# Moving the per-group scatter one-hots of the message layers from GpSimd to VectorE in bf16 with a ScalarE widening copy, with new semaphores and two new arena buffers

A Trainium2 kernel in raw Bass, reviewed for correctness before it was run.

## The reference

~~~python
import numpy as np
import jax
import jax.numpy as jnp
def _softmax(x, axis=-1):
    return jax.nn.softmax(x, axis=axis)
def _gelu(x):
    return jax.nn.gelu(x, approximate=True)
def _silu(x):
    return jax.nn.silu(x)
def _sigmoid(x):
    return jax.nn.sigmoid(x)
def _layernorm(x, axis=-1, eps=1e-05):
    m = jnp.mean(x, axis=axis, keepdims=True)
    v = jnp.var(x, axis=axis, keepdims=True)
    return (x - m) / jnp.sqrt(v + eps)
def _scatter_add(tgt, idx, src, axis=0):
    return tgt.at[idx].add(src)
def _segment_sum(src, seg, n):
    return jax.ops.segment_sum(src, seg, n)
kernel_name = 'mk_gnn_resnorm_d2_gnn_r32_5ad580'
def setup_inputs(seed: int=0):
    np.random.seed(seed)
    _w = jnp.asarray
    def _rec_inputs():
        import jax
        import jax.numpy as jnp
        _gk = jax.random.key(seed)
        x = -0.0005121 + 1.001 * jax.random.normal(jax.random.fold_in(_gk, 1), (3125, 64), jnp.float32)
        src = jax.random.randint(jax.random.fold_in(_gk, 2), (100000,), 0, 3125, jnp.int32)
        dst = jnp.minimum((3125 * jax.random.uniform(jax.random.fold_in(_gk, 3), (100000,)) ** 2.0).astype(jnp.int32), 99999)
        _o = jnp.argsort(dst, stable=True)
        src = src[_o]
        dst = dst[_o]
        edge_attr_16 = 0.000254156 + 0.999948 * jax.random.normal(jax.random.fold_in(_gk, 11), (100000, 16), jnp.float32)
        edge_type_4 = jax.random.randint(jax.random.fold_in(_gk, 13), (100000,), 0, 4, jnp.int32)
        return (x, src, dst, edge_attr_16, edge_type_4)
    x, src, dst, edge_attr_16, edge_type_4 = _rec_inputs()
    def _L0_gnn_setup():
        import jax, jax.numpy as jnp
        import numpy as np
        N_NODES = 50000
        N_EDGES = 25000
        HID = 64
        EDGE_DIM = 16
        MSG_STEPS = 3
        def _mlp(x, W1, b1, W2, b2):
            h = jax.nn.silu(x @ W1 + b1)
            return h @ W2 + b2
        key = jax.random.key(seed)
        ks = jax.random.split(key, 12)
        s_in = lambda fan_in: 1.0 / np.sqrt(fan_in)
        node_state = jax.random.normal(ks[0], (N_NODES, HID), dtype=jnp.float32)
        edge_index = jax.random.randint(ks[1], (2, N_EDGES), 0, N_NODES, dtype=jnp.int64)
        edge_attr = jax.random.normal(ks[2], (N_EDGES, EDGE_DIM), dtype=jnp.float32)
        W1e = jax.random.normal(ks[3], (2 * HID + EDGE_DIM, HID), dtype=jnp.float32) * s_in(2 * HID + EDGE_DIM)
        b1e = jnp.zeros((HID,), dtype=jnp.float32)
        W2e = jax.random.normal(ks[4], (HID, HID), dtype=jnp.float32) * s_in(HID)
        b2e = jnp.zeros((HID,), dtype=jnp.float32)
        W1n = jax.random.normal(ks[5], (2 * HID, HID), dtype=jnp.float32) * s_in(2 * HID)
        b1n = jnp.zeros((HID,), dtype=jnp.float32)
        W2n = jax.random.normal(ks[6], (HID, HID), dtype=jnp.float32) * s_in(HID)
        b2n = jnp.zeros((HID,), dtype=jnp.float32)
        return {'node_state': node_state, 'edge_index': edge_index, 'edge_attr': edge_attr, 'W1e': W1e, 'b1e': b1e, 'W2e': W2e, 'b2e': b2e, 'W1n': W1n, 'b1n': b1n, 'W2n': W2n, 'b2n': b2n}
    _L0_gnn_all = _L0_gnn_setup()
    _L0_gnn_in = {k: v for k, v in _L0_gnn_all.items() if k in ('W1e', 'b1e', 'W2e', 'b2e', 'W1n', 'b1n', 'W2n', 'b2n')}
    del _L0_gnn_all
    def _L1_gnn_setup():
        import jax, jax.numpy as jnp
        import numpy as np
        N_NODES = 3125
        N_EDGES = 50000
        IN_CH = 64
        HID_CH = 64
        OUT_CH = 64
        NUM_REL = 4
        def _rgcn_layer(x, W, root, b, src, dst, edge_type, n_nodes):
            R = W.shape[0]
            seg = edge_type * n_nodes + dst
            msgs = x[src]
            agg = jax.ops.segment_sum(msgs, seg, num_segments=R * n_nodes)
            cnt = jax.ops.segment_sum(jnp.ones(seg.shape, x.dtype), seg, num_segments=R * n_nodes)
            agg = (agg / jnp.maximum(cnt, 1.0)[:, None]).reshape(R, n_nodes, -1)
            return x @ root + b + jnp.einsum('rni,rio->no', agg, W)
        key = jax.random.key(seed)
        ks = jax.random.split(key, 12)
        def lin(k, shape, fan_in):
            return jax.random.normal(k, shape, dtype=jnp.float32) * (1.0 / np.sqrt(fan_in))
        x = jax.random.normal(ks[0], (N_NODES, IN_CH), dtype=jnp.float32)
        edge_index = jax.random.randint(ks[1], (2, N_EDGES), 0, N_NODES, dtype=jnp.int64)
        edge_type = jax.random.randint(ks[2], (N_EDGES,), 0, NUM_REL, dtype=jnp.int64)
        return {'x': x, 'W0': lin(ks[3], (NUM_REL, IN_CH, HID_CH), IN_CH), 'root0': lin(ks[4], (IN_CH, HID_CH), IN_CH), 'b0': jnp.zeros((HID_CH,), jnp.float32), 'W1': lin(ks[5], (NUM_REL, HID_CH, HID_CH), HID_CH), 'root1': lin(ks[6], (HID_CH, HID_CH), HID_CH), 'b1': jnp.zeros((HID_CH,), jnp.float32), 'W2': lin(ks[7], (NUM_REL, HID_CH, OUT_CH), HID_CH), 'root2': lin(ks[8], (HID_CH, OUT_CH), HID_CH), 'b2': jnp.zeros((OUT_CH,), jnp.float32), 'edge_index': edge_index, 'edge_type': edge_type}
    _L1_gnn_all = _L1_gnn_setup()
    _L1_gnn_in = {k: v for k, v in _L1_gnn_all.items() if k in ('W0', 'root0', 'b0', 'W1', 'root1', 'b1', 'W2', 'root2', 'b2')}
    del _L1_gnn_all
    return {'x': x, 'src': src, 'dst': dst, 'edge_attr_16': edge_attr_16, 'edge_type_4': edge_type_4, 'L0_gnn_W1e': _L0_gnn_in['W1e'], 'L0_gnn_b1e': _L0_gnn_in['b1e'], 'L0_gnn_W2e': _L0_gnn_in['W2e'], 'L0_gnn_b2e': _L0_gnn_in['b2e'], 'L0_gnn_W1n': _L0_gnn_in['W1n'], 'L0_gnn_b1n': _L0_gnn_in['b1n'], 'L0_gnn_W2n': _L0_gnn_in['W2n'], 'L0_gnn_b2n': _L0_gnn_in['b2n'], 'L1_gnn_W0': _L1_gnn_in['W0'], 'L1_gnn_root0': _L1_gnn_in['root0'], 'L1_gnn_b0': _L1_gnn_in['b0'], 'L1_gnn_W1': _L1_gnn_in['W1'], 'L1_gnn_root1': _L1_gnn_in['root1'], 'L1_gnn_b1': _L1_gnn_in['b1'], 'L1_gnn_W2': _L1_gnn_in['W2'], 'L1_gnn_root2': _L1_gnn_in['root2'], 'L1_gnn_b2': _L1_gnn_in['b2']}
def reference(x, src, dst, edge_attr_16, edge_type_4, L0_gnn_W1e, L0_gnn_b1e, L0_gnn_W2e, L0_gnn_b2e, L0_gnn_W1n, L0_gnn_b1n, L0_gnn_W2n, L0_gnn_b2n, L1_gnn_W0, L1_gnn_root0, L1_gnn_b0, L1_gnn_W1, L1_gnn_root1, L1_gnn_b1, L1_gnn_W2, L1_gnn_root2, L1_gnn_b2):
    import jax
    import jax.numpy as jnp
    def _L0_gnn_ref(node_state, edge_index, edge_attr, W1e, b1e, W2e, b2e, W1n, b1n, W2n, b2n):
        import jax, jax.numpy as jnp
        import numpy as np
        N_NODES = 50000
        N_EDGES = 25000
        HID = 64
        EDGE_DIM = 16
        MSG_STEPS = 3
        def _mlp(x, W1, b1, W2, b2):
            h = jax.nn.silu(x @ W1 + b1)
            return h @ W2 + b2
        src, dst = (edge_index[0], edge_index[1])
        n = node_state.shape[0]
        deg = jax.ops.segment_sum(jnp.ones((dst.shape[0],), node_state.dtype), dst, num_segments=n)
        deg = jnp.maximum(deg, 1.0)[:, None]
        h = node_state
        for _ in range(MSG_STEPS):
            msg_in = jnp.concatenate([h[src], h[dst], edge_attr], axis=1)
            msg = _mlp(msg_in, W1e, b1e, W2e, b2e)
            agg = jax.ops.segment_sum(msg, dst, num_segments=n) / deg
            h = h + _mlp(jnp.concatenate([h, agg], axis=1), W1n, b1n, W2n, b2n)
        return h
    def _L1_gnn_ref(x, W0, root0, b0, W1, root1, b1, W2, root2, b2, edge_index, edge_type):
        import jax, jax.numpy as jnp
        import numpy as np
        N_NODES = 3125
        N_EDGES = 50000
        IN_CH = 64
        HID_CH = 64
        OUT_CH = 64
        NUM_REL = 4
        def _rgcn_layer(x, W, root, b, src, dst, edge_type, n_nodes):
            R = W.shape[0]
            seg = edge_type * n_nodes + dst
            msgs = x[src]
            agg = jax.ops.segment_sum(msgs, seg, num_segments=R * n_nodes)
            cnt = jax.ops.segment_sum(jnp.ones(seg.shape, x.dtype), seg, num_segments=R * n_nodes)
            agg = (agg / jnp.maximum(cnt, 1.0)[:, None]).reshape(R, n_nodes, -1)
            return x @ root + b + jnp.einsum('rni,rio->no', agg, W)
        src, dst = (edge_index[0], edge_index[1])
        n = x.shape[0]
        h = jax.nn.relu(_rgcn_layer(x, W0, root0, b0, src, dst, edge_type, n))
        h = jax.nn.relu(_rgcn_layer(h, W1, root1, b1, src, dst, edge_type, n))
        return _rgcn_layer(h, W2, root2, b2, src, dst, edge_type, n)
    edge_index = jnp.stack([src, dst])
    x = _layernorm(x + _L0_gnn_ref(x, edge_index, edge_attr_16, L0_gnn_W1e, L0_gnn_b1e, L0_gnn_W2e, L0_gnn_b2e, L0_gnn_W1n, L0_gnn_b1n, L0_gnn_W2n, L0_gnn_b2n), axis=-1)
    x = _layernorm(x + _L1_gnn_ref(x, L1_gnn_W0, L1_gnn_root0, L1_gnn_b0, L1_gnn_W1, L1_gnn_root1, L1_gnn_b1, L1_gnn_W2, L1_gnn_root2, L1_gnn_b2, edge_index, edge_type_4), axis=-1)
    return x
_drawn_inputs = setup_inputs
def setup_inputs(seed=0):
    import zlib
    import numpy as np
    out = dict(_drawn_inputs(seed))
    spreads = {'L0_gnn_b1e': (0.0, 0.1),
     'L0_gnn_b2e': (0.0, 0.1),
     'L0_gnn_b1n': (0.0, 0.1),
     'L0_gnn_b2n': (0.0, 0.1),
     'L1_gnn_b0': (0.0, 0.1),
     'L1_gnn_b1': (0.0, 0.1),
     'L1_gnn_b2': (0.0, 0.1)}
    factors = {'edge_attr_16': 3.5}
    for name, (base, spread) in spreads.items():
        noise = np.random.default_rng([zlib.crc32(name.encode()), seed]).standard_normal(out[name].shape)
        drawn = base * np.exp(spread * noise) if base else spread * noise
        out[name] = jnp.asarray(drawn.astype(out[name].dtype))
    for name, factor in factors.items():
        out[name] = (out[name] * factor).astype(out[name].dtype)
    return out
~~~

## The kernel before

This version passed the check below.

Parts that the change does not touch are left out, as marked.

~~~python
from contextlib import ExitStack
import concourse.bass as bass
from concourse import mybir
ALU = mybir.AluOpType
ACT = mybir.ActivationFunctionType
X_AXIS = mybir.AxisListType.X
F32 = mybir.dt.float32
BF16 = mybir.dt.bfloat16
I32 = mybir.dt.int32
U32 = mybir.dt.uint32
I16 = mybir.dt.int16
P = 128
HID = 64
EPS = 1e-5
GT = 8
REC = HID + 4
SRCLOC, PLACE, TYPE, PT = HID, HID + 1, HID + 2, HID + 3
PER_BANK = 512 // REC
SPAN = 2
K3 = 3 * HID
ROWW = 2 * K3
def gnn_kernel(nc, x, src, dst, edge_attr, edge_type, W1e, b1e, W2e, b2e, W1n, b1n, W2n, b2n,
               rel_w, rel_root, rel_b, out):
    N = x.shape[0]
    E, ED = edge_attr.shape
    R = rel_w[0].shape[0]
    NB = -(-N // P)
    NP = NB * P
    LAST = N - (NB - 1) * P
    EP = 125
    EC = E // EP
    EG = EC // GT
    NS = -(-NB // SPAN)
    KEYS = NB * NS
    NG = -(-((E + KEYS * (P - 1)) // P + NB * (GT - 1)) // GT)
    NG += -NG % 4
    NT = NG * GT
    QUADS = NG // 4
    TP = NT // P
    GP = NG // 2
    BANKS = -(-NB // PER_BANK)
    CH = -(-NB // 4)
    ROOTS = -(-NB // 8)
    LAYERS = 3
    HC = 32
    CHUNKS = EC // HC
    assert EP * EC == E and EG % 2 == 0 and GT * ED == P and R == 4 and NT % P == 0 and GP <= P and EC % HC == 0
    recs = nc.dram_tensor("recs", [NT * P, REC], F32, kind="Internal").ap()
    ends_d = nc.dram_tensor("ends_d", [1, KEYS], F32, kind="Internal").ap()
    rows_d = nc.dram_tensor("rows_d", [2, NT, P], BF16, kind="Internal").ap()
# ... lines 51 to 54 left out
    with ExitStack() as ctx:
        def sb(name, shape, dt=F32):
            return ctx.enter_context(nc.sbuf_tensor(name, shape, dt))
        def ps(name, shape, dt=F32):
            return ctx.enter_context(nc.psum_tensor(name, shape, dt))
        def sem(name):
            return ctx.enter_context(nc.semaphore(name))
# ... lines 62 to 106 left out
        WORDS = 27200
# ... lines 108 to 133 left out
        for s in range(2):
            t, at = carve(at, GT * NS // 2, BF16, EP)
            s_hot.append(t.rearrange("p (e k) -> p e k", k=NS))
        bt_b, at = carve(at, GT * P // 2, BF16, NB)
        bt_b = bt_b.rearrange("k (j e) -> k j e", e=P)
# ... lines 139 to 148 left out
        for s in range(2):
            t, at = carve(at, GT, I32, EP)
            addr_out.append(t)
            t, at = carve(at, GT * REC, F32, EP)
            rec_out.append(t.rearrange("p (j w) -> p j w", w=REC))
            t, at = carve(at, P, F32, EP)
            ea.append(t)
            t, at = carve(at, P, F32, P)
            ea_t.append(t)
        no_edge, at = carve(at, GT * REC)
        no_edge = no_edge.rearrange("p (j w) -> p j w", w=REC)
# ... lines 160 to 166 left out
        at = 0
        row_in, rec_in, ohT, oh, z, msg = [], [], [], [], [], []
        for s in range(4):
            t, at = carve(at, GT * P, BF16)
            row_in.append(t.rearrange("p (m e) -> p m e", m=2))
        for s in range(2):
            t, at = carve(at, 3 * GT * P // 2, BF16)
            ohT.append(t.rearrange("p (m e) -> p m e", m=3))
        loops_at = at
        for s in range(4):
            t, at = carve(at, GT * REC)
            rec_in.append(t.rearrange("p (j w) -> p j w", w=REC))
        for s in range(2):
            t, at = carve(at, GT * P)
            oh.append(t.rearrange("p (j n) -> p j n", n=P))
        for s in range(2):
            t, at = carve(at, GT * HID)
            z.append(t.rearrange("p (j f) -> p j f", f=HID))
        for s in range(2):
            t, at = carve(at, GT * REC)
            msg.append(t.rearrange("p (j w) -> p j w", w=REC))
        mean_t, at = carve(at, NP, F32, HID + 1)
        hidden, at = carve(at, NP, F32, HID)
        mean_n, at = carve(at, NB * (HID + 1))
        mean_n = mean_n.rearrange("p (b w) -> p b w", b=NB)
        rows_sb, at = carve(at, TP * P, BF16)
        rows_sb = rows_sb.rearrange("q (m c p) -> q m c p", m=2, p=P)
        at = loops_at
        oh4, gb, part_sum, agg_t = [], [], [], []
        for s in range(2):
            t, at = carve(at, GT * R * P // 2, BF16)
            oh4.append(t.rearrange("p (j w) -> p j w", j=GT))
        for s in range(2):
            t, at = carve(at, GT * K3 // 2, BF16)
            gb.append(t.rearrange("p (j w) -> p j w", j=GT))
        for s in range(2):
            t, at = carve(at, R * HID)
            part_sum.append(t)
        acc, at = carve(at, NB * R * HID)
        for s in range(2):
            t, at = carve(at, GT * P)
            agg_t.append(t.rearrange("p (b m n) -> p b m n", b=4, m=2))
        tiles_i = sb("tiles_i", [NB, NS], I32)
        tiles_f = sb("tiles_f", [NB, NS])
# ... lines 211 to 271 left out
        meta_loaded = [sem(f"meta_loaded{s}") for s in range(4)]
        meta_kept = sem("meta_kept")
        rows_turned = sem("rows_turned")
        rows_cast = sem("rows_cast")
# ... lines 276 to 302 left out
        rel_mm = sem("rel_mm")
        rel_out = sem("rel_out")
        layer_out = sem("layer_out")
        stored = sem("stored")
        rec_loaded = [sem(f"rec_loaded{s}") for s in range(4)]
        rows_loaded = [sem(f"rows_loaded{s}") for s in range(4)]
        ohT_made = sem("ohT_made")
        gathered = sem("gathered")
        gat_read = sem("gat_read")
        z_ready = sem("z_ready")
        msg_ready = sem("msg_ready")
        oh_made = sem("oh_made")
        oh_go = sem("oh_go")
        summed = sem("summed")
        acc_read = sem("acc_read")
        added = sem("added")
        PRE = 4
        def done(n):
            return n + 1 + PRE
        def group_loop(eng, body):
            body(0, 0)
            with eng.Fori(0, QUADS - 1) as i:
                for u in range(1, 5):
                    body(4 * i + u, u)
            for g in range(NG - 3, NG):
                body(g, g % 4)
        def uses(l, g, u):
            if isinstance(g, int):
                return QUADS * l + g // 4 + 1
            return None
        def nth_use(l, i, u):
            return 16 * (QUADS * l + i + u // 4 + 1)
        def ring_loop(eng, body):
            body(0, 0, 0)
            with eng.Fori(0, QUADS - 1) as i:
                for u in range(1, 5):
                    body(4 * i + u, u, i)
            for g in range(NG - 3, NG):
                body(g, g % 4, g // 4)
        block = ctx.enter_context(nc.Block())
        @block.sync
        def _(sp):
# ... lines 345 to 359 left out
            sp.dma_start(ends_b, ends_d.to_broadcast([P, KEYS])).then_inc(ends_in, 16)
            with sp.Fori(1, EG // 2) as i:
                for s in range(2):
                    load_attr(2 * i + s, s)
# ... lines 364 to 366 left out
            for s in range(2):
                sp.wait_ge(rec_stored[s], 16 * GT * (EG // 2))
            with sp.Fori(0, QUADS) as i:
                for u in range(4):
                    sp.wait_ge(meta_kept, done(4 * i + u - 4))
                    sp.dma_start(rec_in[u].rearrange("p j w -> p (j w)"),
                                 recs_by_group[:, bass.ds(4 * i + u, 1), :].rearrange("p a w -> p (a w)")
                                 ).then_inc(meta_loaded[u], 16)
            sp.wait_ge(rows_cast, TP // 2)
            for m in range(2):
                sp.dma_start(rows_d[m].rearrange("(c q) p -> q c p", q=P), rows_sb[:, m, :, :]
                             ).then_inc(rows_stored, 16)
            sp.wait_ge(meta_kept, done(NG - 1))
            sp.wait_ge(rows_stored, 32)
            for l in range(2 * LAYERS):
                with sp.Fori(0, QUADS) as i:
                    for u in range(4):
                        n = l * NG + 4 * i + u
                        sp.wait_ge(ohT_made, done(n - 4))
                        m = 2 if l < LAYERS else 1
                        sp.dma_start(row_in[u][:, 0:m, :],
                                     rows_by_group[0:m, bass.ds(4 * i + u, 1), :].rearrange("m a e -> a m e")
                                     .to_broadcast([P, m, GT * P])).then_inc(rows_loaded[u], 16)
                        if l < LAYERS:
                            sp.wait_ge(z_ready, done(n - 4))
                            sp.wait_ge(oh_made, done(n - 4))
                            sp.dma_start(rec_in[u].rearrange("p j w -> p (j w)"),
                                         recs_by_group[:, bass.ds(4 * i + u, 1), :].rearrange("p a w -> p (a w)")
                                         ).then_inc(rec_loaded[u], 16)
            sp.wait_ge(normed, 2)
            sp.dma_start(out[0:(NB - 1) * P, :].rearrange("(b p) f -> p b f", p=P),
                         hn[:, 0:NB - 1, :]).then_inc(stored, 16)
            sp.dma_start(out[(NB - 1) * P:N, :], hn[0:LAST, NB - 1, :]).then_inc(stored, 16)
            sp.wait_ge(stored, 32)
        @block.gpsimd
        def _(pool):
            pool.memset(ident[:], 0.0).then_inc(pool_step, 1)
            pool.memset(ones[:], 1.0).then_inc(pool_step, 1)
            pool.iota(iota_i[:], [[1, 512]], base=0, channel_multiplier=0).then_inc(consts_made, 1)
            pool.iota(lane_i[:], [[P, 2]], base=0, channel_multiplier=1).then_inc(consts_made, 1)
            pool.iota(tile_i[:], [[1, TP]], base=0, channel_multiplier=TP).then_inc(consts_made, 1)
            pool.iota(gtile_i[:], [[GT, 2]], base=0, channel_multiplier=2 * GT).then_inc(consts_made, 1)
            pool.wait_ge(pool_step, 2)
            pool.affine_select(out=ident[:], in_=ident[:], compare_op=ALU.not_equal, fill=1.0,
                               base=0, pattern=[[-1, P]], channel_multiplier=1).then_inc(consts_made, 1)
            pool.affine_select(out=before[:], in_=ones[:], compare_op=ALU.is_gt, fill=0.0,
                               base=0, pattern=[[1, P]], channel_multiplier=-1).then_inc(consts_made, 1)
            for q in (oh_made, added):
                pool.sem_inc(q, PRE)
            pool.wait_ge(recs_blank, 16)
            with pool.Fori(0, EG // 2) as i:
                for s in range(2):
                    pool.wait_ge(rec_made, 2 * i + s + 1)
                    pool.sem_inc(scatter_go, 1)
                    for j in range(GT):
                        pool.indirect_dma_start(
                            recs, bass.IndirectOffsetOnAxis(ap=addr_out[s][:, j:j + 1].bitcast(U32), axis=0),
                            rec_out[s][:, j, :], None).then_inc(rec_stored[s], 16)
            pool.wait_ge(meta_kept, done(NG - 1))
            for l in range(LAYERS):
                with pool.Fori(0, QUADS) as i:
                    for u in range(4):
                        n = l * NG + 4 * i + u
                        pool.wait_ge(rec_loaded[u], 16 * (QUADS * l + 1) + 16 * i)
                        pool.wait_ge(summed, done(n - 2))
                        pool.sem_inc(oh_go, 1)
                        for j in range(GT):
                            ins = pool.tensor_scalar(oh[u % 2][:, j, :], iota_f[:], rec_in[u][:, j, PLACE:PLACE + 1],
                                                     None, ALU.is_equal)
                        ins.then_inc(oh_made, 1)
            pool.wait_ge(tables_in, 32)
            for k in range(LAYERS):
                if k == 0:
                    pool.wait_ge(normed, 1)
                else:
                    pool.wait_ge(layer_out, k)
                pool.memset(acc, 0.0).then_inc(acc_zeroed, 1)
                pool.wait_ge(acc_zeroed, k + 1)
                with pool.Fori(0, QUADS) as i:
                    for u in range(4):
                        m = k * NG + 4 * i + u
                        reg = pool.alloc_register(f"acc_at{k}_{u}")
                        pool.load([reg], goff[0:1, bass.ds(3 * (4 * i + u) + 2, 1)])
                        to = pool.snap(reg, min_val=0, max_val=R * HID * (NB - 1))
                        pool.wait_ge(acc_read, done(m))
                        pool.wait_ge(added, done(m - 1))
                        at = acc[:, bass.ds(to, R * HID)]
                        pool.tensor_tensor(at, at, part_sum[u % 2], ALU.add).then_inc(added, 1)
                        pool.free_register(reg)
        @block.scalar
        def _(act):
            act.wait_ge(zeroed, 1)
            act.dma_start(recs_by_group, no_edge.rearrange("p j w -> p (j w)").unsqueeze(1)
                          .to_broadcast([P, NG, GT * REC])).then_inc(recs_blank, 16)
            for i in range(GT):
                act.dma_start(we8[ED * i:ED * (i + 1), i, :], W1e[2 * HID:2 * HID + ED, :]).then_inc(weights_in, 16)
# ... lines 463 to 471 left out
            for c in range(CHUNKS):
                act.wait_ge(hist_mm, c + 1)
                act.copy(hist[:, HC * NS * c:HC * NS * (c + 1)], work[c % 4][0:NB, 0:HC * NS]).then_inc(hist_out, 1)
            for l in range(LAYERS):
                for m in range(2):
# ... lines 477 to 481 left out
            def turn_state(t):
                for c in range(CH):
                    w = P * len(chunk(c))
                    act.wait_ge(turn_mm, CH * t + c + 1)
                    act.copy(cat[0:HID, 512 * c:512 * c + w], work[c % 2][0:HID, 0:w]).then_inc(turn_out, 1)
            def split_terms(l):
                for c in range(CH + 1):
                    if c < CH:
                        n = len(chunk(c))
                        act.wait_ge(term_mm, CH * l + c + 1)
                        act.copy(table[:, 4 * c:4 * c + n, :, 0, :],
                                 work[c % 4][:, 0:P * n].rearrange("p (b m f) -> p b m f", b=n, m=2)
                                 ).then_inc(split_high, 1)
                    if c > 0:
                        n = len(chunk(c - 1))
                        act.wait_ge(split_rest, CH * l + c)
                        act.copy(table[:, 4 * c - 4:4 * c - 4 + n, :, 1, :], rest[:, 4 * c - 4:4 * c - 4 + n, :, :]
                                 ).then_inc(split_mid, 1)
            for q in (meta_kept, gat_read, msg_ready):
                act.sem_inc(q, PRE)
            def rank_copies(g, s):
                act.wait_ge(hots_turned, g + 1)
                t = hot_turned[0:NB, :].rearrange("k (j e) -> k j e", e=P)[:, :, 0:EP]
                act.copy(bt_b[:, :, 0:EP], t)
                act.copy(bt_f[:, :, 0:EP], t).then_inc(hots_t_out, 1)
                act.wait_ge(ea_turned, done(g))
                act.copy(ea_t[s][:, 0:EP], ea_turned_ps[:, P * s:P * s + EP]).then_inc(ea_t_out, 1)
            for s in range(2):
                rank_copies(s, s)
            with act.Fori(1, EG // 2) as i:
                for s in range(2):
                    rank_copies(2 * i + s, s)
            turn_state(0)
            split_terms(0)
            with act.Fori(0, QUADS) as i:
                for u in range(4):
                    act.wait_ge(meta_loaded[u], 16 * i + 16)
                    act.copy(meta_t[:, bass.ds(GT * (4 * i + u), GT), :], rec_in[u][:, :, HID:REC]
                             ).then_inc(meta_kept, 1)
            for r in range(TP // 2):
                act.wait_ge(rows_turned, r + 1)
                act.copy(rows_sb.rearrange("q m c p -> q (m c p)")[:, 512 * r:512 * r + 512], work[r % 4]
                         ).then_inc(rows_cast, 1)
            for l in range(2 * LAYERS):
                if 0 < l < LAYERS:
                    split_terms(l)
                if l >= LAYERS:
                    k = l - LAYERS
                    if k == 0:
                        act.wait_ge(var_ready, 1)
                        act.activation(stat[:, 2, :], stat[:, 1, :], ACT.Sqrt, bias=eps[:, 0:1],
                                       scale=1.0 / HID).then_inc(sd_ready, 1)
                    turn_state(1 + k)
                with act.Fori(0, QUADS) as i:
                    for u in range(4):
                        n = l * NG + 4 * i + u
                        if l < LAYERS:
                            act.wait_ge(z_ready, done(n))
                            act.wait_ge(summed, done(n - 2))
                            act.activation(msg[u % 2][:, :, 0:HID], z[u % 2], ACT.Silu).then_inc(msg_ready, 1)
                        else:
                            act.wait_ge(summed, done(n - 2))
                            for h in range(2):
                                act.wait_ge(gathered, done(2 * n + h))
                                act.copy(gb[u % 2][:, 4 * h:4 * h + 4, :],
                                         gat[:, 1024 * h:1024 * h + 1024].rearrange("p (j w) -> p j w", j=4)
                                         [:, :, 0:K3]).then_inc(gat_read, 1)
                if l < LAYERS:
                    for c in range(CH):
                        w = P * len(chunk(c))
                        act.wait_ge(mean_turned, CH * l + c + 1)
                        act.copy(mean_t[:, 512 * c:512 * c + w], work[c % 2][0:HID + 1, 0:w]).then_inc(mean_t_out, 1)
                    for c in range(CH):
                        w = P * len(chunk(c))
                        act.wait_ge(agg_mm, CH * l + c + 1)
                        act.copy(cat[HID:P, 512 * c:512 * c + w], work[2 + c % 2][HID:P, 0:w]).then_inc(agg_out, 1)
                    for c in range(CH):
                        w = P * len(chunk(c))
                        act.wait_ge(hidden_mm, CH * l + c + 1)
                        act.activation(hidden[:, 512 * c:512 * c + w], work[c % 2][0:HID, 0:w], ACT.Silu,
                                       bias=b1n_c[:, 0:1]).then_inc(hidden_out, 1)
                else:
                    for c in range(CH):
                        n = len(chunk(c))
                        act.wait_ge(agg_turned, CH * k + c + 1)
                        for a in range(0, 2 * n, 4):
                            b = min(a + 4, 2 * n)
                            ins = act.copy(agg_t[c % 2].rearrange("p b m n -> p (b m n)")[:, a * P:b * P],
                                           accp[c % 2][:, a * P:b * P])
                        ins.then_inc(agg_t_out, 1)
# ... lines 572 to 575 left out
        def _(pe):
            pe.wait_ge(consts_made, 6)
            pe.wait_ge(consts_cast, 1)
            for c in range(CHUNKS):
# ... lines 580 to 585 left out
                ins.then_inc(hist_mm, 1)
            for q in (ea_turned, gathered, summed):
                pe.sem_inc(q, PRE)
            def turn_hots(g):
                pe.wait_ge(hots_made, g + 1)
# ... lines 591 to 669 left out
            pe.wait_ge(split_low, CH)
            pe.wait_ge(meta_kept, done(NG - 1))
            for r in range(TP // 2):
                if r >= 4:
# ... lines 674 to 686 left out
            for l in range(2 * LAYERS):
# ... lines 688 to 694 left out
                else:
                    k = l - LAYERS
                    if k == 0:
# ... lines 698 to 706 left out
                        pe.wait_ge(normed, 1)
                    else:
                        pe.wait_ge(layer_out, k)
                    turn_state(1 + k, x1 if k == 0 else hn)
                    pe.wait_ge(turn_out, CH * (2 + k))
                    pe.wait_ge(x_split, k + 1)
                def gather(g, u, l=l):
                    n = l * NG + g
                    s = u % 2
                    regs, off = load_off(offsets, GT * g, GT, [SPAN * ROWW * (NS - 1)] * GT)
                    if l < LAYERS:
                        dregs, (dst_off,) = load_off(goff, 3 * g, 1, [ROWW * (NB - 1) + K3])
                        regs = regs + dregs
                    pe.wait_ge(ohT_made, done(n))
                    for j in range(GT):
                        if j % 4 == 0:
                            pe.wait_ge(gat_read, done(2 * (n - 1) + j // 4))
                        at = gat[:, 256 * j:256 * j + K3]
                        pe.matmul(at, ohT[s][:, 0, j * P:(j + 1) * P], table_flat[:, bass.ds(off[j], K3)],
# ... lines 726 to 735 left out
                def add_up(g, u, l=l):
                    n = l * NG + g
                    s = u % 2
                    if l < LAYERS:
                        w = REC if l == 0 else HID
                        regs, (to,) = load_off(goff, 3 * g + 1, 1, [512 * (BANKS - 1) + REC * (PER_BANK - 1)])
                        pe.wait_ge(oh_made, done(n))
                        pe.wait_ge(msg_ready, done(n))
                        for j in range(GT):
                            ins = pe.matmul(sums[:, bass.ds(to, w)], oh[s][:, j, :], msg[s][:, j, 0:w],
                                            start=False, stop=True, skip_group_check=True)
                        ins.then_inc(summed, 1)
                        for r in regs:
                            pe.free_register(r)
                    else:
                        m = n - LAYERS * NG
                        pe.wait_ge(oh_made, done(n))
                        pe.wait_ge(gat_read, done(2 * n + 1))
                        pe.wait_ge(acc_read, done(m - 2))
                        for r in range(R):
                            for j in range(GT):
                                ins = pe.matmul(accp[s][:, 256 * r:256 * r + K3], oh4[s][:, j, r * P:(r + 1) * P],
                                                gb[s][:, j, :], start=j == 0, stop=j == GT - 1)
                        ins.then_inc(summed, 1)
                def stage(g, u):
                    gather(g, u)
                    if not isinstance(g, int) or g > 0:
                        add_up(g - 1, u - 1)
                group_loop(pe, stage)
                add_up(NG - 1, NG - 1)
                if l < LAYERS:
                    pe.wait_ge(mean_ready, l + 1)
# ... lines 768 to 787 left out
                    for c in range(CH):
# ... lines 789 to 792 left out
                        pe.matmul(work[2 + c % 2][0:HID, 0:w], w2n[:], hidden[:, 512 * c:512 * c + w],
                                  start=True, stop=True).then_inc(delta_mm, 1)
                else:
                    def relate(c):
                        pe.wait_ge(agg_t_out, CH * k + c + 1)
# ... lines 798 to 820 left out
        def _(dve):
# ... lines 822 to 896 left out
            STEPS = 7
            def rank(g, s, loaded=None, last=False):
                dve.wait_ge(same_mm, g + 1)
                dve.tensor_tensor(behind[:, :, 0:EP],
                                  same[0:EP, :].rearrange("p (j e) -> p j e", e=P)[:, :, 0:EP],
                                  not_before[0:EP, 0:EP].unsqueeze(1).to_broadcast([EP, GT, EP]),
                                  ALU.mult).then_inc(behind_made, 1)
                if not last:
                    rank_hots(g + 1, 1 - s)
                dve.wait_ge(rank_mm, g + 1)
# ... lines 907 to 916 left out
                kept(6, dve.tensor_scalar(slot_i, slot_i, 7, GT - 1, ALU.logical_shift_right, ALU.bitwise_and))
                if loaded is not None:
                    dve.wait_ge(rec_stored[s], loaded)
                dve.tensor_tensor(addr_out[s], bits_i, slot_i, ALU.bitwise_or).then_inc(rank_step, 1)
# ... lines 921 to 930 left out
            for j in range(TP):
                step(dve.tensor_scalar(ends_scratch, ends_b, tile_f[:, j:j + 1], None, ALU.is_le, ALU.add,
                                       accum_out=key_f[:, j:j + 1]))
            step(dve.tensor_tensor(passed, tile_f[:].unsqueeze(2).to_broadcast([P, TP, NB - 1]),
# ... lines 935 to 943 left out
            step(dve.tensor_tensor(gpassed, gpassed, block_step[:].unsqueeze(1).to_broadcast([P, 2, NB - 1]),
                                   ALU.mult))
            step(dve.tensor_reduce(gout_f[:], gpassed, X_AXIS, ALU.add))
            dve.tensor_scalar(goff_i[:, :, 0], gblk_f[:], float(ROWW), float(K3), ALU.mult, ALU.add)
            dve.tensor_copy(goff_i[:, :, 1], gout_f[:])
            dve.tensor_scalar(goff_i[:, :, 2], gblk_f[:], float(R * HID), None, ALU.mult).then_inc(tables_made, 1)
            with dve.Fori(1, EG // 2 - 1) as i:
                for s in range(2):
                    rank(2 * i + s, s, 16 * GT * i)
            for s in range(2):
                rank(EG - 2 + s, s, 16 * GT * (EG // 2 - 1), last=s == 1)
            dve.wait_ge(rec_made, EG)
            for q in (ohT_made, z_ready, acc_read):
                dve.sem_inc(q, PRE)
            def split_terms(l):
                for c in range(CH + 1):
                    if c < CH:
                        n = len(chunk(c))
                        dve.wait_ge(split_high, CH * l + c + 1)
                        dve.tensor_tensor(rest[:, 4 * c:4 * c + n, :, :],
                                          work[c % 4][:, 0:P * n].rearrange("p (b m f) -> p b m f", b=n, m=2),
                                          table[:, 4 * c:4 * c + n, :, 0, :], ALU.subtract).then_inc(split_rest, 1)
                    if c > 0:
                        n = len(chunk(c - 1))
                        dve.wait_ge(split_mid, CH * l + c)
# ... lines 969 to 978 left out
            def norm(t, res):
                step(dve.tensor_reduce(stat[:, 0, :], v[:], X_AXIS, ALU.add))
                step(dve.tensor_scalar(stat[:, 0, :], stat[:, 0, :], 1.0 / HID, None, ALU.mult))
                step(dve.tensor_tensor(v[:], v[:], stat[:, 0, :].unsqueeze(2).to_broadcast([P, NB, HID]),
                                       ALU.subtract))
# ... lines 984 to 990 left out
            for l in range(2 * LAYERS):
                if 0 < l < LAYERS:
                    split_terms(l)
                if l >= LAYERS:
                    k = l - LAYERS
                    if k == 0:
# ... lines 997 to 1005 left out
                        dve.wait_ge(rel_in, 16 * 6 * LAYERS)
                    else:
                        dve.wait_ge(layer_out, k)
                    split_state(x1 if k == 0 else hn)
                def transposed_hots(g, u, i, l=l):
                    n = l * NG + g
                    s = u % 2
                    dve.wait_ge(rows_loaded[u % 4], nth_use(l, i, u) if not isinstance(g, int)
                                else 16 * (QUADS * l + g // 4 + 1))
                    dve.wait_ge(gathered, done(2 * (n - 2) + 1))
                    m = 2 if l < LAYERS else 1
                    for h in range(2):
                        ins = dve.tensor_scalar(ohT[s][:, h, :], row_in[u % 4][:, 0, :], lane[:, h:h + 1], None,
                                                ALU.is_equal)
                    if l < LAYERS:
                        ins = dve.tensor_scalar(ohT[s][:, 2, :], row_in[u % 4][:, 1, :], lane[:, 0:1], None,
                                                ALU.is_equal)
                    ins.then_inc(ohT_made, 1)
                def messages(g, u, i, l=l):
                    n = l * NG + g
                    s = u % 2
                    rec = rec_in[u % 4]
                    dve.wait_ge(msg_ready, done(n - 2))
                    for h in range(2):
                        dve.wait_ge(gathered, done(2 * n + h))
                        dve.tensor_reduce(z[s][:, 4 * h:4 * h + 4, :],
                                          gat[:, 1024 * h:1024 * h + 1024].rearrange("p (j w) -> p j w", j=4)
                                          [:, :, 0:K3].rearrange("p j (k f) -> p j f k", k=3),
                                          X_AXIS, ALU.add).then_inc(gat_read, 1)
                    dve.wait_ge(rec_loaded[u % 4], nth_use(l, i, u) if not isinstance(g, int)
                                else 16 * (QUADS * l + g // 4 + 1))
                    if l == 0:
                        dve.wait_ge(summed, done(n - 2))
                        dve.tensor_tensor(msg[s][:, :, HID:REC], iota_r[:].unsqueeze(1).to_broadcast([P, GT, R]),
                                          rec[:, :, TYPE:TYPE + 1].to_broadcast([P, GT, R]), ALU.is_equal)
                    dve.wait_ge(gat_read, done(2 * n + 1))
                    dve.tensor_tensor(z[s], z[s], rec[:, :, 0:HID], ALU.add).then_inc(z_ready, 1)
                def type_hots(g, u, l=l):
                    n = l * NG + g
                    s = u % 2
                    dve.wait_ge(summed, done(n - 2))
                    for j in range(GT):
                        ins = dve.tensor_scalar(oh4[s][:, j, :], iota_s[:],
                                                meta_t[:, bass.ds(GT * g + j, 1), PT - HID], None, ALU.is_equal)
                    ins.then_inc(oh_made, 1)
                def sum_parts(g, u, l=l):
                    n = l * NG + g
                    m = n - LAYERS * NG
                    s = u % 2
                    dve.wait_ge(summed, done(n))
                    dve.wait_ge(added, done(m - 2))
                    dve.tensor_reduce(part_sum[s].rearrange("p (r f) -> p r f", r=R),
                                      accp[s].rearrange("p (r w) -> p r w", r=R)[:, :, 0:K3]
                                      .rearrange("p r (k f) -> p r f k", k=3), X_AXIS, ALU.add).then_inc(acc_read, 1)
                def group(g, u, i):
                    known = isinstance(g, int)
                    if not known or g < NG - 1:
                        transposed_hots(g + 1, u + 1, i)
                    if l < LAYERS:
                        messages(g, u, i)
                    else:
                        type_hots(g, u)
                        if not known or g > 0:
                            sum_parts(g - 1, u - 1)
                transposed_hots(0, 0, 0)
                ring_loop(dve, group)
                if l < LAYERS:
                    dve.wait_ge(summed, done(l * NG + NG - 1))
                    if l == 0:
                        for c in range(BANKS):
# ... lines 1076 to 1078 left out
                            ins = dve.tensor_scalar(inv_cnt[:, bs[0]:bs[-1] + 1, :], bank_view(sums_v, c, HID, REC),
                                                    1.0, None, ALU.max)
                        step(ins)
                        dve.reciprocal(inv_cnt[:], inv_cnt[:])
                        dve.tensor_scalar(mean_n[:, :, HID], deg[:, 0, :], 1.0, None, ALU.min)
                        step(dve.tensor_scalar(deg[:, 1, :], deg[:, 0, :], 1.0, None, ALU.max))
                        step(dve.reciprocal(deg[:, 2, :], deg[:, 1, :]))
                    for c in range(BANKS):
# ... lines 1087 to 1091 left out
                    for c in range(CH):
# ... lines 1093 to 1095 left out
                        dve.scalar_tensor_tensor(out=at, in0=work[2 + c % 2][0:HID, 0:w], scalar=b2n_c[:, 0:1],
                                                 in1=at, op0=ALU.add, op1=ALU.add).then_inc(state_ready, 1)
                else:
                    sum_parts(NG - 1, NG - 1)
                    dve.wait_ge(added, done((k + 1) * NG - 1))
                    for c in range(CH):
                        b, e = chunk(c)[0], chunk(c)[-1] + 1
                        at = acc[:, R * HID * b:R * HID * e].rearrange("p (b r f) -> p b r f", r=R, f=HID)
                        dve.tensor_tensor(at, at, inv_cnt[:, b:e, :].unsqueeze(3).to_broadcast([P, e - b, R, HID]),
                                          ALU.mult).then_inc(agg_ready, 1)
                    to = v[:] if k == LAYERS - 1 else hn
                    for c in range(CH):
                        b, n = chunk(c)[0], len(chunk(c))
# ... lines 1109 to 1113 left out
                    if k < LAYERS - 1:
                        dve.tensor_scalar(hn, hn, 0.0, None, ALU.max).then_inc(layer_out, 1)
                    else:
                        step(dve.tensor_tensor(v[:], v[:], x1, ALU.add))
                        norm(2, hn)
_L0 = ['L0_gnn_' + n for n in ('W1e', 'b1e', 'W2e', 'b2e', 'W1n', 'b1n', 'W2n', 'b2n')]
_INS = ['x', 'src', 'dst', 'edge_attr_16', 'edge_type_4'] + _L0 + [
    f'L1_gnn_{n}{l}' for n in ('W', 'root', 'b') for l in range(3)]
def kernel(**inputs):
# ... lines 1123 to 1128 left out
    for name in _INS:
        a = _np.ascontiguousarray(inputs[name])
        arrays[f"in_{name}_dram"] = a
        args.append(nc.dram_tensor(f"in_{name}_dram", a.shape, _mybir.dt.from_np(a.dtype), kind="ExternalInput").ap())
    out = nc.dram_tensor("out_0_dram", args[0].shape, _mybir.dt.float32, kind="ExternalOutput").ap()
# ... lines 1134 to 1137 left out
~~~

## The change

In the three message-passing layers, the one-hot matrix that scatters edge messages to node rows was built in fp32 by GpSimd. The change builds it on VectorE as bf16 (`oh_b`), where a 16-bit `tensor_scalar` can run in a faster mode. ScalarE then widens it into the fp32 `oh` that the TensorE sum already consumes. The handshake is split into `oh_b_made` (VectorE to ScalarE and the loader), `oh_made` (ScalarE to TensorE and back to VectorE) and `oh4_made` (type one-hots of the relational layers), and the GpSimd loop is removed.

~~~diff
--- before.py
+++ after.py
@@ -184,8 +184,12 @@
             z.append(t.rearrange("p (j f) -> p j f", f=HID))
         for s in range(2):
             t, at = carve(at, GT * REC)
             msg.append(t.rearrange("p (j w) -> p j w", w=REC))
+        oh_b = []
+        for s in range(2):
+            t, at = carve(at, GT * P // 2, BF16)
+            oh_b.append(t.rearrange("p (j n) -> p j n", n=P))
         mean_t, at = carve(at, NP, F32, HID + 1)
         hidden, at = carve(at, NP, F32, HID)
         mean_n, at = carve(at, NB * (HID + 1))
         mean_n = mean_n.rearrange("p (b w) -> p b w", b=NB)
@@ -311,9 +315,10 @@
         gat_read = sem("gat_read")
         z_ready = sem("z_ready")
         msg_ready = sem("msg_ready")
         oh_made = sem("oh_made")
-        oh_go = sem("oh_go")
+        oh4_made = sem("oh4_made")
+        oh_b_made = sem("oh_b_made")
         summed = sem("summed")
         acc_read = sem("acc_read")
         added = sem("added")
         PRE = 4
@@ -388,9 +393,9 @@
                                      rows_by_group[0:m, bass.ds(4 * i + u, 1), :].rearrange("m a e -> a m e")
                                      .to_broadcast([P, m, GT * P])).then_inc(rows_loaded[u], 16)
                         if l < LAYERS:
                             sp.wait_ge(z_ready, done(n - 4))
-                            sp.wait_ge(oh_made, done(n - 4))
+                            sp.wait_ge(oh_b_made, done(n - 4))
                             sp.dma_start(rec_in[u].rearrange("p j w -> p (j w)"),
                                          recs_by_group[:, bass.ds(4 * i + u, 1), :].rearrange("p a w -> p (a w)")
                                          ).then_inc(rec_loaded[u], 16)
             sp.wait_ge(normed, 2)
@@ -410,10 +415,9 @@
             pool.affine_select(out=ident[:], in_=ident[:], compare_op=ALU.not_equal, fill=1.0,
                                base=0, pattern=[[-1, P]], channel_multiplier=1).then_inc(consts_made, 1)
             pool.affine_select(out=before[:], in_=ones[:], compare_op=ALU.is_gt, fill=0.0,
                                base=0, pattern=[[1, P]], channel_multiplier=-1).then_inc(consts_made, 1)
-            for q in (oh_made, added):
-                pool.sem_inc(q, PRE)
+            pool.sem_inc(added, PRE)
             pool.wait_ge(recs_blank, 16)
             with pool.Fori(0, EG // 2) as i:
                 for s in range(2):
                     pool.wait_ge(rec_made, 2 * i + s + 1)
@@ -421,20 +425,8 @@
                     for j in range(GT):
                         pool.indirect_dma_start(
                             recs, bass.IndirectOffsetOnAxis(ap=addr_out[s][:, j:j + 1].bitcast(U32), axis=0),
                             rec_out[s][:, j, :], None).then_inc(rec_stored[s], 16)
-            pool.wait_ge(meta_kept, done(NG - 1))
-            for l in range(LAYERS):
-                with pool.Fori(0, QUADS) as i:
-                    for u in range(4):
-                        n = l * NG + 4 * i + u
-                        pool.wait_ge(rec_loaded[u], 16 * (QUADS * l + 1) + 16 * i)
-                        pool.wait_ge(summed, done(n - 2))
-                        pool.sem_inc(oh_go, 1)
-                        for j in range(GT):
-                            ins = pool.tensor_scalar(oh[u % 2][:, j, :], iota_f[:], rec_in[u][:, j, PLACE:PLACE + 1],
-                                                     None, ALU.is_equal)
-                        ins.then_inc(oh_made, 1)
             pool.wait_ge(tables_in, 32)
             for k in range(LAYERS):
                 if k == 0:
                     pool.wait_ge(normed, 1)
@@ -496,9 +488,9 @@
                         n = len(chunk(c - 1))
                         act.wait_ge(split_rest, CH * l + c)
                         act.copy(table[:, 4 * c - 4:4 * c - 4 + n, :, 1, :], rest[:, 4 * c - 4:4 * c - 4 + n, :, :]
                                  ).then_inc(split_mid, 1)
-            for q in (meta_kept, gat_read, msg_ready):
+            for q in (meta_kept, gat_read, msg_ready, oh_made):
                 act.sem_inc(q, PRE)
             def rank_copies(g, s):
                 act.wait_ge(hots_turned, g + 1)
                 t = hot_turned[0:NB, :].rearrange("k (j e) -> k j e", e=P)[:, :, 0:EP]
@@ -535,10 +527,12 @@
                 with act.Fori(0, QUADS) as i:
                     for u in range(4):
                         n = l * NG + 4 * i + u
                         if l < LAYERS:
+                            act.wait_ge(oh_b_made, done(n))
+                            act.wait_ge(summed, done(n - 2))
+                            act.copy(oh[u % 2], oh_b[u % 2]).then_inc(oh_made, 1)
                             act.wait_ge(z_ready, done(n))
-                            act.wait_ge(summed, done(n - 2))
                             act.activation(msg[u % 2][:, :, 0:HID], z[u % 2], ACT.Silu).then_inc(msg_ready, 1)
                         else:
                             act.wait_ge(summed, done(n - 2))
                             for h in range(2):
@@ -748,9 +742,9 @@
                         for r in regs:
                             pe.free_register(r)
                     else:
                         m = n - LAYERS * NG
-                        pe.wait_ge(oh_made, done(n))
+                        pe.wait_ge(oh4_made, m + 1)
                         pe.wait_ge(gat_read, done(2 * n + 1))
                         pe.wait_ge(acc_read, done(m - 2))
                         for r in range(R):
                             for j in range(GT):
@@ -952,9 +946,9 @@
                     rank(2 * i + s, s, 16 * GT * i)
             for s in range(2):
                 rank(EG - 2 + s, s, 16 * GT * (EG // 2 - 1), last=s == 1)
             dve.wait_ge(rec_made, EG)
-            for q in (ohT_made, z_ready, acc_read):
+            for q in (ohT_made, z_ready, acc_read, oh_b_made):
                 dve.sem_inc(q, PRE)
             def split_terms(l):
                 for c in range(CH + 1):
                     if c < CH:
@@ -1024,17 +1018,22 @@
                 def messages(g, u, i, l=l):
                     n = l * NG + g
                     s = u % 2
                     rec = rec_in[u % 4]
+                    dve.wait_ge(rec_loaded[u % 4], nth_use(l, i, u) if not isinstance(g, int)
+                                else 16 * (QUADS * l + g // 4 + 1))
+                    dve.wait_ge(oh_made, done(n - 2))
+                    for j in range(GT):
+                        ins = dve.tensor_scalar(oh_b[s][:, j, :], iota_b[:], rec[:, j, PLACE:PLACE + 1], None,
+                                                ALU.is_equal)
+                    ins.then_inc(oh_b_made, 1)
                     dve.wait_ge(msg_ready, done(n - 2))
                     for h in range(2):
                         dve.wait_ge(gathered, done(2 * n + h))
                         dve.tensor_reduce(z[s][:, 4 * h:4 * h + 4, :],
                                           gat[:, 1024 * h:1024 * h + 1024].rearrange("p (j w) -> p j w", j=4)
                                           [:, :, 0:K3].rearrange("p j (k f) -> p j f k", k=3),
                                           X_AXIS, ALU.add).then_inc(gat_read, 1)
-                    dve.wait_ge(rec_loaded[u % 4], nth_use(l, i, u) if not isinstance(g, int)
-                                else 16 * (QUADS * l + g // 4 + 1))
                     if l == 0:
                         dve.wait_ge(summed, done(n - 2))
                         dve.tensor_tensor(msg[s][:, :, HID:REC], iota_r[:].unsqueeze(1).to_broadcast([P, GT, R]),
                                           rec[:, :, TYPE:TYPE + 1].to_broadcast([P, GT, R]), ALU.is_equal)
@@ -1046,9 +1045,9 @@
                     dve.wait_ge(summed, done(n - 2))
                     for j in range(GT):
                         ins = dve.tensor_scalar(oh4[s][:, j, :], iota_s[:],
                                                 meta_t[:, bass.ds(GT * g + j, 1), PT - HID], None, ALU.is_equal)
-                    ins.then_inc(oh_made, 1)
+                    ins.then_inc(oh4_made, 1)
                 def sum_parts(g, u, l=l):
                     n = l * NG + g
                     m = n - LAYERS * NG
                     s = u % 2
~~~

## The check

The check is the build for the chip, then a run in the instruction-level simulator with its race detector on. The run must end, and the outputs must be finite and agree with the reference within bounds. The ways it can end:

A. it passes
B. a data race: two accesses to the same memory (SBUF, PSUM or DRAM) that nothing orders, a PSUM bank conflict among them
C. a semaphore race: a wait that different increments can meet, or an increment or clear that is not ordered with a wait and can change what the wait sees
D. deadlock or hang: instructions wait on each other for ever, whether the build finds the cycle, the simulator stops, or the run times out
E. NaN or inf turns up in an output or on the way
F. wrong values: finite, but they differ from the reference by more than the check allows
G. a read of memory that was never written or still holds another tile's data, or an access out of bounds
H. the build refuses the kernel: no space, an operand or instruction that the hardware rules do not allow, or a check of the builder such as low-precision accumulation
I. the chip stops the program with an error

## The review, before the run

Numbers: NB=25, NG=160, QUADS=40, so message groups are n=0..479 and relational groups m=0..479. `done(n)` is n+5.

**`oh_b` (two slots).**
- VectorE writes slot n%2 after `dve.wait_ge(oh_made, done(n - 2))`, so ScalarE has finished reading group n-2.
- ScalarE reads after `act.wait_ge(oh_b_made, done(n))`. The increment sits on the last of eight in-order writes. Safe.

**`oh` (two slots).**
- ScalarE overwrites after `act.wait_ge(summed, done(n - 2))`, which the last matmul reading that slot raises.
- TensorE reads after `oh_made >= done(n)`.
- The `summed` wait moved ahead of the copy and still precedes the `Silu` write to `msg`, so `msg` stays covered.

**`rec_in` (four slots).**
- In the message layers the readers are now all on VectorE. SP reloads after `z_ready` and `oh_b_made` reach `done(n - 4)`, covering the PLACE read, the type read and the add.
- The `rec_loaded` wait moved to the top of `messages` with the same value.

**Counts.**
- `oh_made`: ScalarE adds 4, then one per group, ending at 484. First waits: VectorE at n=0 needs 3, at n=1 needs 4, at n=2 needs 5, which is the copy of group 0.
- `oh_b_made`: VectorE adds 4. SP's first wait is for 1, ScalarE's for 5.
- `oh4_made`: no pre-credit. TensorE waits m+1, and `type_hots` raises it once per group, 480 in all.
- Each semaphore now has one incrementing engine. Before, GpSimd and VectorE both raised `oh_made`.

**Deadlock.**
- VectorE at n needs `oh_made` for n-2. That needs `summed` n-4, which TensorE raises in stage n-3.
- ScalarE at n needs `summed` n-2, raised in stage n-1. That stage needs `gat_read` and `msg_ready` of n-2, and `ohT` of n-1, which VectorE makes before `messages(n-2)`.
- TensorE's gather n needs only `ohT` n and the reductions of n-1.
- SP needs only n-4. Every edge points to earlier work, so there is no cycle.
- The unrolled head and tail keep slot parity: u=1..3 for g=157..159, and `add_up(NG - 1, NG - 1)` uses slot 1.

**Arena.**
- From `loops_at`=7168: `rec_in` ends at 9344, `oh` at 11392, `z` at 12416, `msg` at 13504.
- `oh_b` is 13504..14528. Then `mean_t` ends at 17728, `hidden` at 20928, `mean_n` at 22553 and `rows_sb` at 23833, under 27200.
- The relational carve restarts at `loops_at` and is unchanged. `acc` covers 13312..19712 and overlies `oh_b`. GpSimd's memset waits on `normed`, after VectorE has waited for `summed` of group 479, which depends on the last ScalarE copy.
- `oh4` overlies `oh` and `rec_in`. VectorE's end-of-layer wait on `summed` covers that.
- Against the ranking phase, `oh_b` is first written after `rec_loaded`, which SP issues only after all scatters, `meta_kept` and `rows_stored`. `rows_sb` is written after `rows_turned`, which also follows `meta_kept`.

**GpSimd.** After the scatters it goes to `tables_in` and then `normed`. It needs nothing from the removed loop and still pre-credits `added`.

**Types and numerics.**
- Both matmul operands stay fp32. Indices 0..127 and values 0/1 are exact in bf16, so the one-hot is unchanged.
- A bf16 input with an fp32 per-partition scalar and `is_equal` already occurs for `ohT`. The skill's VectorE page lists `tensor_scalar` among the 16-bit fast-mode operations.
- No PSUM access is added: the copy is SBUF to SBUF.

**Least trust.** `iota_b[:]` is defined in omitted lines and must be 128 wide and exact. A block-sized iota would fail the build. Second is any omitted arena view at a fixed offset inside the shifted range; everything visible is carved in sequence. Omitted uses of `oh_go` or late waits on `oh_made` would also break it, but GpSimd's code is wholly visible and only raises `oh_go`.

A 0.88, B 0.04, C 0.01, D 0.02, E 0.005, F 0.015, G 0.01, H 0.015, I 0.005

Forecast: A

## The result

The version passed the check. It also gave the right result on a Trainium2 chip.

## Which parts matter

Each of these was run through the same check:

- the change without its part at lines 392 to 415 (from `sp.wait_ge(oh_made, done(n - 4))`) of the kernel before: failed with a data race ("RaceCondition: Single-core race (core 0) / WRITE(arena) without proper synchronization with prior op READ(arena) which is Activation instruction #548, but this WRITE is only synchronized with Activation instructions through #547. / Prior Instruction I-1166 : ACT TensorCopy wait:S[summed]>=R[Activation_tmp_1163] out=[dt.float32@arena_set+9344:[[27200, 128], [1, 1024]]] in=[dt.bfloat16@arena_set+27008:[[54400, 128], [1, 1024]]]  update:S[oh_made]++1")
- the change without its part at lines 539 to 752 (from `act.wait_ge(z_ready, done(n))`) of the kernel before: deadlocked ("DeadlockException: Deadlock detected! / simulate(): machine quiescent with 14 timeline(s) still parked — deadlock: /   core 0 I-1176: parked on SemWait { wait: SyncWait { sync_type: semaphore, id: 185, ant_name: Some("z_ready"), wait_mode: sem_ge_reg, wait_value: None, wait_reg: Some("Activation_tmp_1173") }, receive_overhead_ns: 4 }")

## Why

**Reuse of `oh_b`.** VectorE rewrites slot n%2 of `oh_b` in `messages`, and ScalarE reads it in `act.copy(oh[u % 2], oh_b[u % 2]).then_inc(oh_made, 1)`. What orders the rewrite after the read is `dve.wait_ge(oh_made, done(n - 2))`. This line is exact only while the credit on `oh_made` is 4 in all; here ScalarE adds it.

The first part-left-out run shows this. It restores `sp.wait_ge(oh_made, done(n - 4))` and GpSimd's `for q in (oh_made, added):` pre-credit. GpSimd and ScalarE then both add `PRE`, so the credit is 8. The wait at n asks for n+3, which n-5 copies can now meet, meaning the copy of group n-6 instead of n-2.

The detector reported a write to the arena unordered with ACT's copy, which reads bf16 offset 27008 and writes fp32 offset 9344. Counting words, 27008/2 = 13504 is slot 0 of `oh_b`, and 9344 is slot 0 of `oh`.

The message says the write was synchronized only through the ACT instruction just before the copy. That agrees with what still orders VectorE. By count #548 is the copy of group 0, so the rewrite is that of group 2; #547 is the last `rows_sb` copy, which SP waited for (`rows_cast`) before it loaded the rows that VectorE waits for. The writer is not named, so taking it to be VectorE's next `oh_b` build is an inference.

**The producer of `oh_made`.** The second run drops the ScalarE copy and puts back TensorE's relational wait on `oh_made`. `oh_made` then stays at 4.
- In `add_up(0)` TensorE waits for `done(0)` = 5, ahead of raising `summed`.
- VectorE passes groups 0 and 1, which need 3 and 4. It stops in `messages` of group 2, which needs 5, ahead of its `z_ready` increment.
- ScalarE, whose next line needs that increment, parks on `z_ready`, as the message prints.

Nothing was left to raise `oh_made`: an increment was missing, and no ring of waits is needed to explain the hang. The same arithmetic shows why the shipped version gets past this point. The copy of group 0 needs only `oh_b_made` of group 0 and a pre-credited `summed`, so it supplies the fifth count.

**Place of the copy on ScalarE.** The copy stands before `act.wait_ge(z_ready, done(n))`. VectorE raises `oh_b_made` before its reductions, so the copy need not wait for `z`. The moved `summed` wait still precedes both the write of `oh` and the write of `msg`.

**`oh4_made`.** It has no pre-credit, and TensorE waits `m + 1`. Had the wait been `done(m)`, TensorE would want five type one-hots at m=0. VectorE needs `summed` of relational group 0 before building the third, so both would stop (not run).

**Arena.** The two slots fill words 13504 to 14528, ahead of `mean_t`. `acc` overlies them in the relational phase. GpSimd clears it only after `pool.wait_ge(normed, 1)`, and VectorE has by then passed the `summed` wait of group 479, which comes after the last copy.

**Numbers.** Values 0 and 1 and node places 0 to 127 are exact in bf16. The copy widens the 0s and 1s, so TensorE still multiplies two fp32 operands.

**Not settled.** Each run removed two edits at once. The change of SP's wait was not tried alone. By the code either semaphore would do there, because `z_ready` of n-4 already follows every `rec_in` read of that group on VectorE. The need for the separate `oh4_made` was not tried alone either. No timing is shown.

## On a chip

The simulator pass leaves open how the engines overlap in real time and whether the bf16 one-hot is in fact faster. The result states that this version was right on a Trainium2 chip, which covers correctness for that run. The speed rests only on the Trainium skill's VectorE page, which gives bf16 `tensor_scalar` in SBUF its fastest mode, and no measurement is shown.

## The review in hindsight

The forecast was right. The steps that decided it were the `oh_b` line, "VectorE writes slot n%2 after `dve.wait_ge(oh_made, done(n - 2))`", and the count "`oh_made`: ScalarE adds 4, then one per group". Both runs bear on exactly these: doubling the credit gave a race on `oh_b`, and removing the copies left the count at 4 and hung the kernel. Two of the arena sums, the starts of `oh` and `oh_b`, were also confirmed, since the race message prints the offsets that correspond to words 9344 and 13504.

The review's "Each semaphore now has one incrementing engine" was right about the three semaphores of the handshake. It did not spell out what a leftover GpSimd pre-credit would do; the first run, which restored `for q in (oh_made, added):`, shows how much rests on that removal.

## What to carry to other kernels

When the producer of a semaphore moves to another engine, check that its pre-credit still adds up to what the waits assume; here it moved with the producer and the old engine's credit went. In the run where both engines credited it, the double-buffer wait could pass four groups early and the detector found a race. Recount such a semaphore from zero: total credit, first wait that needs a real increment, and the engine that supplies it. A wait whose only producer was left out showed up in the other run as a hang printed on a different semaphore.
